# A change to a kernel

A Trainium2 kernel in raw Bass. Each change is traced through the code before it is run; then its result is given, and at the end why.

## The inputs

From the reference program:

~~~python
kernel_name = 'mk_seq_postln_d2_jaxref_r8_320b33'
~~~

The reference program's inputs, by name, type and shape:

~~~text
L0_attn_x: float32 [1, 2048, 128]
L0_attn_wq: float32 [128, 1024]
L0_attn_wk_down: float32 [128, 64]
L0_attn_wv_down: float32 [128, 64]
L0_attn_wk_up: float32 [32, 128]
L0_attn_wv_up: float32 [32, 128]
L0_attn_wo: float32 [1024, 128]
L0_ffn_w_gate: float32 [352, 128]
L0_ffn_w_up: float32 [352, 128]
L0_ffn_w_down: float32 [128, 352]
L1_attn_Wq: float32 [128, 128]
L1_attn_bq: float32 [128]
L1_attn_Wk: float32 [32, 128]
L1_attn_bk: float32 [32]
L1_attn_Wv: float32 [32, 128]
L1_attn_bv: float32 [32]
L1_attn_Wo: float32 [128, 128]
L1_attn_bo: float32 [128]
L1_ffn_gate_w: float32 [128, 8]
L1_ffn_gate_b: float32 [8]
L1_ffn_expert_w: float32 [8, 128, 128]
L1_ffn_expert_b: float32 [8, 128]
~~~

## The kernel

This version passes the check below. Parts that the changes do not touch are left out, as marked.

~~~python
import numpy as np
import concourse.bass as bass
from concourse import mybir
from contextlib import ExitStack
P = 128
T = 2048
D = 128
NT = T // P
QC = 512
NC = T // QC
QT = QC // P
HG = 4
LAT = 32
SHIFT = 3 * LAT
KR = SHIFT + 1
G0, G1 = 2, 4
HD0, HD1 = 128, 8
FF = 352
FB = 16
NE = 8
EPS = 1e-5
NEG = -1e30
VW0, VW1 = 64, 32
EXPONENT = 0x7f800000
NS = 4
NP_RING = 8
LEAD = 1 / 4
QUANT_STAGES = 11
CONST_W = 4 * P + 12
def constants():
    c = np.zeros((P, CONST_W), np.float32)
    i = np.arange(P)
    c[:, 0:P] = np.eye(P)
    c[:, P:2 * P] = np.where(i[:, None] > i[None, :], NEG, 0.0)
    c[:, 2 * P:3 * P] = np.where(i[None, :] > i[:, None], NEG, 0.0)
    for h in range(HG):
        c[:, 3 * P + h] = (i < SHIFT) & ((i % LAT) // HD1 == h)
    c[:, 3 * P + 4:3 * P + 8] = -0.5
    return c
def build(nc, A):
    f32, f32r, bf16, u32 = mybir.dt.float32, mybir.dt.float32r, mybir.dt.bfloat16, mybir.dt.uint32
    ACT, ALU, AX = mybir.ActivationFunctionType, mybir.AluOpType, mybir.AxisListType.X
    ctx = ExitStack()
    with ctx:
        def sb(name, shape, dt=f32):
            return ctx.enter_context(nc.sbuf_tensor(name, shape, dt))
        def flat(x):
            return x.rearrange("p q d -> p (q d)")
        def sem(name):
            return ctx.enter_context(nc.semaphore(name))
        const = sb("const", [P, CONST_W])
        ident, head_mask, minus_half = const[:, 0:P], const[:, 3 * P:3 * P + 4], const[:, 3 * P + 4:3 * P + 8]
        ident_b = sb("ident_b", [P, P], bf16)
        mask_kq = sb("mask_kq", [P, P], bf16)
        mask_qk = sb("mask_qk", [P, P], bf16)
        X = sb("X", [P, NT, D])
        XT = sb("XT", [P, T])
        KO0 = sb("KO0", [KR, G0, T], f32r)
        KO1 = sb("KO1", [KR, G1, T], f32r)
        QO = sb("QO", [KR, 3, HG, QC], f32r)
        QBUF = [QO[:, b, :, :] for b in range(3)] + [KO0[:, 0, :].rearrange("p (h q) -> p h q", h=HG)]
        QB = sb("QB", [SHIFT, QC], f32r)
        V0 = sb("V0", [P, NT, G0, VW0])
        V1 = sb("V1", [P, NT, G1, VW1])
        MP = sb("MP", [P, 4, HG, QT, NC])
        MS = sb("MS", [P, HG * QT])
        MR = sb("MR", [HG * QT, P], f32r)
        PR = sb("PR", [P, NP_RING, QC])
        OS = sb("OS", [P, 2, QC])
        OR = sb("OR", [P, QT, HG])
        ON = sb("ON", [P, QT, D])
        ONT = sb("ONT", [P, G0, QC])
        R = sb("R", [P, QT, D])
        ST = sb("ST", [P, QT, 6])
        MV = sb("MV", [P, QT, 2])
        VE = sb("VE", [P, QT])
        RS = sb("RS", [P, QT])
        wkd = sb("wkd", [P, G0 * LAT])
        wvd = sb("wvd", [P, G0 * LAT])
        wup = sb("wup", [LAT, 2, HD0])
        wupT = sb("wupT", [P, 2, LAT])
        WQF = sb("WQF", [P, G0, P])
        WK3 = sb("WK3", [P, G0, SHIFT])
        WVO = sb("WVO", [P, G0, D])
        wg = sb("wg", [P, 3, D])
        wu = sb("wu", [P, 3, D])
        wd = sb("wd", [P, FF])
        WGT = sb("WGT", [P, FF])
        WUT = sb("WUT", [P, FF])
        WDT = sb("WDT", [P, 3, D])
        NQ = QT * FF
        qa = sb("qa", [P, NQ])
        qc = sb("qc", [P, NQ])
        qs = sb("qs", [P, NQ // FB])
        qr = sb("qr", [P, NQ // FB])
        H = sb("H", [P, QT, FF])
        wq = flat(H[:, :, :])[:, 0:1024]
        wqT = qc[:, 0:1024].rearrange("p (h d) -> p h d", d=D)
        XQ = sb("XQ", [P, QT, D])
        XQT = sb("XQT", [P, QC])
        HQT = sb("HQT", [P, QT, 3, P])
        wo = HQT[:, :, :, :].rearrange("p q j d -> p (q j) d")[:, 0:8, :]
        Wq1, Wo1 = sb("Wq1", [P, D]), sb("Wo1", [P, D])
        Wkv1 = sb("Wkv1", [2 * LAT, D])
        WQ1T, WO1T = sb("WQ1T", [P, D]), sb("WO1T", [P, D])
        WKV1T = sb("WKV1T", [P, 2 * LAT])
        WQ13 = sb("WQ13", [P, G1, SHIFT])
        WK13 = sb("WK13", [P, G1, SHIFT])
        bq3 = sb("bq3", [SHIFT, G1])
        bk3 = sb("bk3", [SHIFT, G1])
        bv_b = sb("bv_b", [P, LAT])
        bo_b = sb("bo_b", [P, D])
        gb_b = sb("gb_b", [P, NE])
        gw = sb("gw", [P, NE])
        ew = sb("ew", [P, NE, D])
        eb = sb("eb", [NE, D])
        X2T = XQT
        ACC, GWT = XQ, HQT[0:NE, :, 0, :]
        TMP = [x[:, 0:NE * D].rearrange("p (e d) -> p e d", e=NE) for x in (qa, qc)]
        OUT = sb("OUT", [P, QT, D])
        UNUSED = sb("UNUSED", [P, 1])
        GL = sb("GL", [P, QT, NE])
        GP = sb("GP", [P, QT, NE])
        G2 = sb("G2", [P, QT, NE])
        GM = sb("GM", [P, QT, 1])
        GS = sb("GS", [P, QT, 1])
        GW = sb("GW", [P, QT, NE])
        ps = ctx.enter_context(nc.psum_tensor("ps", [P, 8, QC], f32))
        OUT_BANKS = (4, 5)
        SCORE_BANKS = (2, 3)
        ld = {n: sem("loaded_" + n) for n in ("x", "attn0", "ffn0", "attn1", "moe", "const")}
        side_full = sem("side_full")
        side_free = [sem(f"side_free{b}") for b in range(NS)]
        shifted = sem("shifted")
        ones_set = sem("ones_set")
        heads_copied = sem("heads_copied")
        made = sem("made")
        chain = sem("chain")
        score_full = sem("score_full")
        exp_done = sem("exp_done")
        pv_done = sem("pv_done")
        out_free = sem("out_free")
        weights_ready = sem("weights_ready")
        q_base = sem("q_base")
        q_ready = sem("q_ready")
        var_ready = sem("var_ready")
        rstd_ready = sem("rstd_ready")
        logits_ready = sem("logits_ready")
        act_out = sem("act_out")
        summed = sem("summed")
        pool_chain = sem("pool_chain")
        tile_out = sem("tile_out")
        stored = sem("stored")
        consts_set = sem("consts_set")
        block = ctx.enter_context(nc.Block())
        def buffer_of(layer, it):
            return it % 3 if layer == 0 else it
        def queries(layer, c, g, it):
            return [("q1" if layer else "q0", g, c, buffer_of(layer, it))]
        def maxima(layer, c, g, it, chunks=None):
            top = c + 1 if layer == 0 else NC
            return [("max", layer, h, q, kc, c, g, buffer_of(layer, it)) for h in range(HG) for q in range(QT)
                    for kc in chunks or range(top)]
        def keys0(c):
            return [("xT", c)] + [("k0", g, c) for g in range(G0)] + [("v0", c)]
        def outs0(c, g):
            return [("out0", b, c, g) for b in range(2)]
        def gaps(text, steps):
            numbers = [int(n) for n in text.split()]
            assert len(numbers) == len(steps)
            return list(zip(numbers, steps))
        def quantised(name, *rest):
            return [(1, (name, *rest, stage)) for stage in range(QUANT_STAGES)]
        def attended0(c):
            return (gaps("4 3 4", [("on0", 1), ("y0", c), ("norm0", c)])
                    + quantised("quant_x", c, 0) + quantised("quant_x", c, 1)
                    + gaps("2 3 1 1 1 1 2 1 1 1", [("xq", c)] + [("gate", q) for q in range(QT)] + [("silu",)]
                           + [("up", q) for q in range(QT)]))
        def rest0(c):
            out = []
            for q in range(QT):
                h = quantised("quant_h", q)
                out += h[:3] + ([(0, ("hqT", q - 1))] if q else []) + h[3:]
            return out + gaps("3 3 4 2 3 1 1 1 1", [("hqT", QT - 1), ("down", c), ("norm1", c), ("x2T", c)]
                              + [("k1", g, c) for g in range(G1)] + [("v1", c)])
        def chunk1(c):
            return (gaps("4 2 4 3 2 3 3 1 1 1 1 0 2 2 0", [("on1", c), ("y1", c), ("norm2", c), ("x3T", c), ("logits", c),
                         ("gate_exp",), ("gate_w",), ("expert", 0, 0), ("expert", 0, 1), ("gwT", c), ("ebias", c),
                         ("sum", 0), ("expert", 1, 0), ("expert", 1, 1), ("sum", 1)])
                    + gaps("2 2 0 2 2 0 4 3", [("expert", 2, 0), ("expert", 2, 1), ("sum", 2), ("expert", 3, 0),
                                               ("expert", 3, 1), ("sum", 3), ("stats", c), ("final", c)]))
        fold = [("wqT", 0), ("wqT", 1), ("wupT",), ("fold_q",), ("fold_o",)]
        ffn_weights = (sum((quantised("quant_w", piece) for piece in range(5)), [])
                       + gaps("1 2 1 1", [("w1T",), ("wgT",), ("wuT",), ("wdT",)]))
        iters0 = [(c, g) for c in range(NC) for g in range(G0)]
        SCALE = (HD0 ** -0.5, HD1 ** -0.5)
        KO = (KO0, KO1)
        VO = (V0, V1)
        MADE = ("row_max", "quant_x", "quant_h", "norm1", "norm2", "gate_w")
        QUANTS = ("quant_x", "quant_h", "quant_w")
        BY_VECTOR = ("norm0", "quant_w", "stats", "final") + MADE
        BY_SCALAR = ("silu", "gate_exp")
        BANKLESS = BY_VECTOR + BY_SCALAR + ("sum",)
        ON_ACT = ("xT", "wqT", "wupT", "fold_q", "fold_o", "v0", "wgT", "wuT", "wdT", "w1T", "on0", "on1", "xq",
                  "gate", "hqT", "x2T", "x3T", "gwT", "shift")
        def key_tiles(layer, c):
            return (c + 1) * QT if layer == 0 else NT
        def first_query(layer, c, kt):
            return max(0, kt - c * QT) * P if layer == 0 else 0
        def interleave(behind, many):
            total = sum(gap for gap, _ in behind)
            scale = min(1, len(many) / total) if behind else 1
            out, taken, at = [], 0, 0
            for gap, step in behind:
                at += gap * scale
                out += many[taken:int(at)] + [step]
                taken = int(at)
            return out + many[taken:]
        def iteration(layer, c, g, beside, behind, urgent, carry, it):
            slots = key_tiles(layer, c) * HG
            early, late = beside[:HG - 1], interleave(behind, beside[HG - 1:])
            for slot in range(slots):
                yield ("scores", layer, c, g, it, slot // HG, slot % HG)
                if slot < HG - 1:
                    yield from early[slot:slot + 1]
                elif slot == HG - 1:
                    yield from carry + urgent
                else:
                    n, m = len(late), slots - HG
                    yield from late[n * (slot - HG) // m:n * (slot - HG + 1) // m]
                    if slot % HG == HG - 1:
                        for h in range(HG):
                            yield ("products", layer, c, g, it, slot // HG - 1, h)
        def last_products(layer, c, g, it):
            return [("products", layer, c, g, it, key_tiles(layer, c) - 1, h) for h in range(HG)]
        def stream(part, with_queries=True):
            out, starts, at, before = [], [], 0, 0
            for entry in part:
                layer, c, g, it = entry[:4]
                todo = maxima(*entry)
                n = len(todo)
                asked = ((keys0(c) if layer == 0 and g == 0 else []) + queries(layer, c, g, it)) if with_queries else []
                lead = before * 2 / 3
                out += [(at - lead + 0.7 * lead * i / len(asked) - 0.1, s) for i, s in enumerate(asked)]
                out += [(at + i, s) for i, s in enumerate(todo)]
                if len(entry) == 4 or NC - 1 in entry[4]:
                    b = buffer_of(layer, it)
                    out += [(at + n - 0.5, ("row_max", layer, c, b)), (at + n + 2.5, ("shift", layer, c, b))]
                starts.append(at)
                at, before = at + n, n
            return sorted(out, key=lambda e: e[0]), starts, at
        def between(out, lo, hi):
            return [s for place, s in out if lo <= place < hi]
        def steps0():
            part = [(0, c, g, i) for i, (c, g) in enumerate(iters0)]
            work, starts, end = stream(part)
            cuts = [a + int((b - a) * LEAD) for a, b in zip(starts[1:], starts[2:] + [end])] + [end + HG, end + HG]
            before = between(work, -1, cuts[0])
            FFN_A, FFN_B = 2 * QUANT_STAGES, 4 * QUANT_STAGES
            yield from before[:1] + fold + before[1:5] + interleave(ffn_weights[:FFN_A], before[5:])
            carry, outs, behind = [], [], ffn_weights[FFN_A:FFN_B]
            cuts = cuts[:-1] + [end + HG]
            for i, (_, c, g, it) in enumerate(part):
                beside = between(work, cuts[i], cuts[i + 1]) if i < len(part) - 1 else []
                if i == len(part) - 1:
                    beside = queries(1, 0, 0, 0) + maxima(1, 0, 0, 0, range(NC - 2))
                yield from iteration(0, c, g, beside, behind, outs, carry, it)
                carry, outs = last_products(0, c, g, it), outs0(c, g)
                behind = attended0(c) if g == G0 - 1 else gaps("4", [("on0", 0)]) + (rest0(c - 1) if c else ffn_weights[FFN_B:])
            yield from carry + outs
            beside = queries(1, 0, 1, 1) + maxima(1, 0, 0, 0, [NC - 2]) + maxima(1, 0, 1, 1, range(NC - 1))
            yield from interleave(attended0(NC - 1) + rest0(NC - 1), beside)
            yield from between(stream([(1, 0, 0, 0, [NC - 1])], False)[0], -1, QC)
        def steps1(c, first, last):
            part = ([(1, c, g, g) for g in range(G1)] + ([] if last else [(1, c + 1, g, g) for g in range(2)]))
            n = len(maxima(*part[0]))
            if first:
                part = [(1, c, 1, 1, [NC - 1])] + part[2:]
                work, starts, end = stream(part)
                work = [e for e in work if e[1][:3] != ("q1", 1, c)]
                till = starts[4] + int(n * LEAD)
                cuts = [i * till // G1 for i in range(G1 + 1)]
                cuts[0] = -1
            else:
                work, starts, end = stream(part)
                cuts = [n * (g + 1) + int(n * LEAD) for g in range(G1 + 1)]
                cuts = [min(cut, end + HG) for cut in cuts]
            carry = [] if first else last_products(1, c, G1 - 1, G1 - 1)
            for g in range(G1):
                outs = [("out1", g - 1)] if g else [] if first else [("out1", G1 - 1)]
                behind = [] if g or first else chunk1(c - 1)
                yield from iteration(1, c, g, between(work, cuts[g], cuts[g + 1]), behind, outs, carry, g)
                carry = last_products(1, c, g, g)
            if last:
                yield from carry + [("out1", G1 - 1)] + interleave(chunk1(c), [])
        def padded(steps):
            steps = list(steps)
            n = sum(is_side(s) for s in steps)
            return steps + [("pad",)] * (-n % NS)
        def is_side(step):
            return step[0] not in ("scores", "products") + BANKLESS
        def name_of(item):
            kind = item[0]
            if kind in ("k0", "k1", "on0", "out0", "hqT", "wqT"):
                return item[:2]
            return (kind, item[3]) if kind == "q0" else (kind,)
        def needs(step):
            kind = step[0]
            if kind == "max":
                _, layer, h, q, kc, c, g, b = step
                return [("q0", b), ("k0", g)] if layer == 0 else [("k1", g)]
            return {"fold_q": [("wqT", 0), ("wqT", 1), ("wupT",)], "fold_o": [("wupT",)],
                    "k0": [("xT",)], "v0": [("xT",)], "q0": [("xT",), ("fold_q",)],
                    "on0": [("out0", 0), ("out0", 1)], "on1": [("out1",)],
                    "y0": [("on0", 0), ("on0", 1), ("fold_o",)], "y1": [("on1",), ("w1T",)],
                    "gate": [("xq",), ("wgT",)], "up": [("wuT",)], "down": [("hqT", q) for q in range(QT)] + [("wdT",)],
                    "k1": [("x2T",), ("w1T",)], "v1": [("x2T",)], "q1": [("x2T",), ("w1T",)],
                    "logits": [("x3T",)], "ebias": [("gwT",)]}.get(kind, [])
        def is_made(step):
            return step[0] in MADE and not (step[0] in QUANTS and step[-1] < QUANT_STAGES - 1)
        def made_for(item):
            kind = item[0]
            return {"shift": ("row_max",), "xq": ("quant_x",), "hqT": ("quant_h", item[-1]), "x2T": ("norm1",), "x3T": ("norm2",),
                    "gwT": ("gate_w",)}.get(kind)
        def name_of_made(step):
            return step[:2] if step[0] == "quant_h" else step[:1]
        def is_zero(value):
            return isinstance(value, int) and value == 0
        class Count:
            def __init__(self, steps):
                kinds = [s[0] for s in steps]
                self.side = sum(is_side(s) for s in steps)
                self.made = sum(is_made(s) for s in steps)
                self.units = kinds.count("scores")
                self.heads = sum(k in ("q0", "k0", "k1") for k in kinds)
                self.rstd = sum(k in ("y0", "down", "y1", "stats") for k in kinds)
                self.acts = sum(k in BY_SCALAR for k in kinds)
                self.logits = kinds.count("logits")
                self.outs = sum(k in ("out0", "out1") for k in kinds)
                self.groups = kinds.count("q0") + kinds.count("q1")
                self.bases = kinds.count("q1")
                self.shifts = kinds.count("shift")
                self.iterations = sum(s[0] == "scores" and s[5:] == (0, 0) for s in steps)
                self.tiles = kinds.count("sum")
                self.chunks = kinds.count("final")
            def plus(self, other, times=1):
                new = Count([])
                new.side = self.side + other.side * times
                new.made = self.made + other.made * times
                new.units = self.units + other.units * times
                new.heads = self.heads + other.heads * times
                new.rstd = self.rstd + other.rstd * times
                new.acts = self.acts + other.acts * times
                new.logits = self.logits + other.logits * times
                new.outs = self.outs + other.outs * times
                new.groups = self.groups + other.groups * times
                new.bases = self.bases + other.bases * times
                new.shifts = self.shifts + other.shifts * times
                new.iterations = self.iterations + other.iterations * times
                new.tiles = self.tiles + other.tiles * times
                new.chunks = self.chunks + other.chunks * times
                return new
        part0 = padded(steps0())
        first1 = padded(steps1(0, True, False))
        n0 = Count(part0)
        n1 = n0.plus(Count(first1))
        loop_steps = Count(padded(steps1(1, False, False)))
        def start_of(c):
            return n1.plus(loop_steps, c - 1)
        def parts(engine, walk):
            walk(part0, Count([]), 0)
            walk(first1, n0, 0)
            with engine.Fori(1, NC - 1) as c:
                walk(padded(steps1(c, False, False)), start_of(c), HG)
            walk(padded(steps1(NC - 1, False, True)), start_of(NC - 1), HG)
        @block.sync
        def _(sp):
            sp.dma_start(const[:, :], A["consts"]).then_inc(ld["const"], 16)
            sp.dma_start(X[:, :, :], A["L0_attn_x"].rearrange("b (t p) d -> p (b t) d", p=P)).then_inc(ld["x"], 16)
            for dst, src in ((wq, A["L0_attn_wq"]), (wkd[:, :], A["L0_attn_wk_down"]),
                             (wvd[:, :], A["L0_attn_wv_down"]), (wup[:, 0, :], A["L0_attn_wk_up"]),
                             (wup[:, 1, :], A["L0_attn_wv_up"]),
                             (wo, A["L0_attn_wo"].rearrange("(h p) d -> p h d", p=P))):
                sp.dma_start(dst, src).then_inc(ld["attn0"], 16)
            for dst, src in ((wg, A["L0_ffn_w_gate"]), (wu, A["L0_ffn_w_up"])):
                sp.dma_start(dst[:, 0:2, :], src[0:2 * P, :].rearrange("(t p) d -> p t d", p=P)).then_inc(ld["ffn0"], 16)
                sp.dma_start(dst[0:FF - 2 * P, 2, :], src[2 * P:FF, :]).then_inc(ld["ffn0"], 16)
            sp.dma_start(wd[:, :], A["L0_ffn_w_down"]).then_inc(ld["ffn0"], 16)
            sp.dma_start(Wq1[:, :], A["L1_attn_Wq"]).then_inc(ld["attn1"], 16)
            sp.dma_start(Wo1[:, :], A["L1_attn_Wo"]).then_inc(ld["attn1"], 16)
            sp.dma_start(Wkv1[0:LAT, :], A["L1_attn_Wk"]).then_inc(ld["attn1"], 16)
            sp.dma_start(Wkv1[LAT:2 * LAT, :], A["L1_attn_Wv"]).then_inc(ld["attn1"], 16)
            for r in range(3):
                sp.dma_start(bq3[r * LAT:(r + 1) * LAT, :],
                             A["L1_attn_bq"].rearrange("(g r) -> r g", g=G1), allow_slow_non_contiguous=True).then_inc(ld["attn1"], 16)
                for j in range(HG):
                    sp.dma_start(bk3[r * LAT + j * HD1:r * LAT + (j + 1) * HD1, :],
                                 A["L1_attn_bk"].rearrange("(g r) -> r g", g=G1), allow_slow_non_contiguous=True).then_inc(ld["attn1"], 16)
            for dst, name, n in ((bv_b, "L1_attn_bv", LAT), (bo_b, "L1_attn_bo", D)):
                sp.dma_start(dst[:, :], A[name].rearrange("(a n) -> a n", a=1).broadcast_to([P, n])).then_inc(ld["attn1"], 16)
            sp.dma_start(gb_b[:, :], A["L1_ffn_gate_b"].rearrange("(a n) -> a n", a=1).broadcast_to([P, NE])).then_inc(ld["moe"], 16)
# ... lines 402 to 405 left out
            def walk(steps, n, lag):
                k, chunks = 0, 0
                for step in steps:
# ... lines 409 to 412 left out
                    elif step[0] == "final":
                        chunks += 1
                        sp.wait_ge(tile_out, n.chunks + chunks)
                        c = step[1]
                        to = out_v[:, c * QT:(c + 1) * QT, :] if isinstance(c, int) else out_v[:, bass.ds(c * QT, QT), :]
                        sp.dma_start(to, OUT[:, :, :]).then_inc(stored, 16)
                    k += is_side(step)
            parts(sp, walk)
            sp.wait_ge(stored, 16 * (NC + 1))
        N_ATTN1 = 16 * (4 + 3 * (1 + HG) + 2)
        @block.tensor
        def _(pe):
            def side_item(item, n, k):
# ... lines 426 to 449 left out
                elif kind in ("k0", "k1"):
                    g, c = item[1:]
                    w = WK3 if kind == "k0" else WK13
                    last = nc.tensor.matmul(bank[0:SHIFT, :], w[:, g, :], XT[:, c * QC:(c + 1) * QC],
                                            start=True, stop=True)
                elif kind == "v0":
# ... lines 456 to 477 left out
                elif kind == "q0":
                    g, c, _ = item[1:]
                    last = nc.tensor.matmul(bank[:, :], WQF[:, g, :], XT[:, c * QC:(c + 1) * QC],
                                            start=True, stop=True)
                elif kind == "q1":
                    g, c, _ = item[1:]
                    src = XT[:, c * QC:(c + 1) * QC] if isinstance(c, int) else XT[:, bass.ds(c * QC, QC)]
                    last = nc.tensor.matmul(bank[0:SHIFT, :], WQ13[:, g, :], src, start=True, stop=True)
                elif kind == "max":
                    layer, h, q, kc, c, g, par = item[1:]
                    n = (q + 1) * P if layer == 0 and kc == c else QC
                    causal = layer == 0 and kc == c
                    last = nc.tensor.matmul(bank[:, 0:n], QBUF[par][0:SHIFT, h, q * P:(q + 1) * P],
                                            KO[layer][0:SHIFT, g, kc * QC:kc * QC + n], start=True, stop=not causal)
                    if causal:
                        last = nc.tensor.matmul(bank[:, n - P:n], ident_b[:, :], mask_qk[:, :], start=False, stop=True)
                elif kind == "shift":
                    last = nc.tensor.transpose(bank[0:HG * QT, 0:P], MS[:, :], ident)
# ... lines 496 to 556 left out
            def scores(step, n, u):
                _, layer, c, g, it, kt, h = step
                nb = SCORE_BANKS[layer]
                q0 = first_query(layer, c, kt)
                causal = layer == 0 and kt >= c * QT
                pe.wait_ge(exp_done, n.units + 4 + max(0, u + 1 - nb))
                dst = ps[:, 8 - nb + u % nb, :]
                m = nc.tensor.matmul(dst[:, q0:QC], KO[layer][:, g, kt * P:(kt + 1) * P], QBUF[buffer_of(layer, it)][:, h, q0:QC],
                                     start=True, stop=not causal)
                if causal:
                    m = nc.tensor.matmul(dst[:, q0:q0 + P], ident_b[:, :], mask_kq[:, :], start=False, stop=True)
                m.then_inc(score_full, 1)
            def products(step, n, u, outs):
                _, layer, c, g, it, kt, h = step
                q0 = first_query(layer, c, kt)
                if kt == 0 and h == 0 and not (layer == 0 and it == 0):
                    pe.wait_ge(out_free, n.outs + outs)
                pe.wait_ge(exp_done, n.units + u + 5)
                if layer == 0:
                    dst = ps[(h % 2) * VW0:(h % 2 + 1) * VW0, OUT_BANKS[h // 2], q0:QC]
                else:
                    dst = ps[h * VW1:(h + 1) * VW1, OUT_BANKS[0], q0:QC]
                nc.tensor.matmul(dst, VO[layer][:, kt, g, :], PR[:, u % NP_RING, q0:QC],
                                 start=kt == 0, stop=kt == key_tiles(layer, c) - 1).then_inc(pv_done, 1)
            q_at = {}
            def walk(steps, n, lag):
                k, u, p, made_here, outs, groups, its = 0, 0, -lag, 0, 0, 0, 0
                at, made_at = {}, {}
                if not is_zero(n.side):
                    for j in range(NS):
                        pe.wait_ge(side_free[j], n.side // NS + 1)
                for step in steps:
# ... lines 589 to 594 left out
                    if kind == "products":
                        products(step, n, p, outs)
                        p += 1
                        continue
                    for name in needs(step):
                        if name in at:
                            j = at[name]
                            pe.wait_ge(side_free[j % NS], n.side // NS + j // NS + 2)
                            if kind == "max":
                                del at[name]
                    if kind == "scores":
                        if step[5:] == (0, 0):
                            if is_zero(n.units) and its == 0:
                                pe.wait_ge(ones_set, 1)
                            its += 1
# ... lines 610 to 615 left out
                    if kind in ("out0", "out1"):
                        outs += 1
                        pe.wait_ge(out_free, n.outs + outs)
                    if kind in ("q0", "q1"):
                        groups += 1
                        q_at[step[3]] = n.groups + groups
                    if kind == "max" and step[7] in q_at:
                        pe.wait_ge(q_ready, q_at.pop(step[7]))
                    if step == ("wqT", 0):
# ... lines 625 to 639 left out
        def _(act):
            def copy(out, in_):
                return nc.scalar.activation(out, in_, ACT.Copy)
            def side_item(item, n, k, lag):
# ... lines 644 to 647 left out
                def full():
                    act.wait_ge(side_full, n.side + k + 1)
                if kind in ("out0", "out1"):
                    b = OUT_BANKS[item[1]] if kind == "out0" else OUT_BANKS[0]
                    if kind == "out1" or item[1] == 0:
                        act.wait_ge(pv_done, n.units + NP_RING - lag + pv_at[0])
                    copy(OS[:, item[1] % 2, :], ps[:, b, :]).then_inc(out_free, 1)
                if kind in ("q0", "k0", "k1"):
                    full()
                    if kind != "q0":
                        dst = KO[kind == "k1"][0:SHIFT, item[1], item[2] * QC:(item[2] + 1) * QC]
                    if kind == "q0":
                        for h in range(HG):
# ... lines 661 to 674 left out
                full()
                if kind == "xT" or kind == "x2T":
                    i = copy(XT[:, item[1] * QC:(item[1] + 1) * QC], bank)
                elif kind == "wqT":
                    i = copy(wqT[:, 4 * item[1]:4 * item[1] + 4, :], tiles)
# ... lines 680 to 695 left out
                elif kind == "w1T":
                    act.wait_ge(ld["attn1"], N_ATTN1)
                    copy(WO1T[:, :], bank[:, P:2 * P])
                    copy(WKV1T[:, :], bank[:, 2 * P:2 * P + 2 * LAT])
                    for g in range(G1):
                        for r in range(3):
                            copy(WQ13[:, g, r * LAT:(r + 1) * LAT], bank[:, g * LAT:(g + 1) * LAT])
# ... lines 703 to 724 left out
            def walk(steps, n, lag):
                k, u, logits = 0, 0, 0
                pv_at[0] = shifts_at[0] = heads_at[0] = 0
                for step in steps:
                    kind = step[0]
                    if kind == "scores":
                        _, layer, c, g, it, kt, h = step
                        q0 = first_query(layer, c, kt)
                        nb = SCORE_BANKS[layer]
                        act.wait_ge(score_full, n.units + u + 1)
                        act.wait_ge(pv_done, n.units + u + 1)
                        nc.scalar.activation(PR[:, u % NP_RING, q0:QC], ps[:, 8 - nb + u % nb, q0:QC], ACT.Exp,
                                             scale=SCALE[layer]).then_inc(exp_done, 1)
                        u += 1
# ... lines 739 to 754 left out
            def pv_seen(steps, step):
                return 1 + sum(s[0] == "products" for s in steps[:[s is step for s in steps].index(True)])
# ... lines 757 to 759 left out
        def _(pool):
# ... lines 761 to 775 left out
            def rstd(n):
                pool.wait_ge(var_ready, n)
                nc.gpsimd.tensor_tensor(RS[:, :], VE[:, :], minus_half, ALU.pow).then_inc(rstd_ready, 1)
            def masked(n, par):
                pool.wait_ge(q_base, n)
                nc.gpsimd.tensor_tensor(QBUF[par][0:SHIFT, 0, :], QB[:, :].bitcast(f32),
                                        head_mask[0:SHIFT, 0:1].broadcast_to([SHIFT, QC]), ALU.mult)
                for h in range(1, HG):
                    m = nc.gpsimd.tensor_scalar(QBUF[par][0:SHIFT, h, :], QB[:, :].bitcast(f32), head_mask[0:SHIFT, h:h + 1],
                                                1.0, ALU.mult, ALU.mult)
                m.then_inc(q_ready, 1)
            def sum_experts(q, links):
                t = TMP[q % 2]
                for w in (4, 2, 1):
                    links = links + 1
                    nc.gpsimd.tensor_tensor(t[:, 0:w, :], t[:, 0:w, :], t[:, w:2 * w, :], ALU.add).then_inc(pool_chain, 1)
                    pool.wait_ge(pool_chain, links)
                nc.gpsimd.tensor_tensor(ACC[:, q, :], ACC[:, q, :], t[:, 0, :], ALU.add).then_inc(summed, 1)
                return links
            def walk(steps, n, lag):
                k, rs, bases, tiles = 0, 0, 0, 0
                for step in steps:
                    kind = step[0]
                    if kind in ("y0", "y1", "down", "stats"):
                        rs += 1
                        rstd(n.rstd + rs)
                    if kind == "q1":
                        bases += 1
                        masked(n.bases + bases, step[3])
# ... lines 805 to 815 left out
        def _(dve):
            v = nc.vector
            S = {"links": 0}
            def link(ins):
                S["links"] += 1
                ins.then_inc(chain, 1)
                dve.wait_ge(chain, S["links"])
            def quantise(stage, out, src, rows, width, end):
                nb = width // FB
                s, a, t = src, qa[0:rows, 0:width], qc[0:rows, 0:width]
                sc, rc = qs[0:rows, 0:nb], qr[0:rows, 0:nb]
                blk = lambda x: x.rearrange("p (n b) -> p n b", b=FB)
                bc = lambda x: x.unsqueeze(2).broadcast_to([rows, nb, FB])
                if S["links"]:
                    dve.wait_ge(chain, S["links"])
                if stage == 0:
                    i = v.tensor_reduce(sc, blk(s), AX, ALU.max, apply_absolute_value=True)
                elif stage == 1:
                    i = v.tensor_scalar(sc, sc, 1.0 / 6.0, 1e-12, ALU.mult, ALU.max)
                elif stage == 2:
                    i = v.reciprocal(rc, sc)
# ... lines 837 to 842 left out
                elif stage == 6:
                    i = v.tensor_scalar(t, t, 1.0, 0.75 * 2 ** 23, ALU.max, ALU.mult)
                elif stage == 7:
                    i = v.tensor_tensor(a, a, t, ALU.add)
                elif stage == 8:
                    i = v.tensor_tensor(a, a, t, ALU.subtract)
                elif stage == 9:
                    i = v.tensor_tensor(blk(out), blk(a), bc(sc), ALU.mult)
                if stage < QUANT_STAGES - 1:
                    S["links"] += 1
                    i.then_inc(chain, 1)
                elif end is not None:
                    v.engine_nop().then_inc(end, 1)
            def statistics(src, out):
                for q in range(QT):
                    i = v.bn_stats(ST[:, q, :], src[:, q, :])
                link(i)
                for q in range(QT):
                    i = v.bn_aggr(MV[:, q, :], ST[:, q, :])
                link(i)
                v.tensor_scalar(VE[:, :], MV[:, :, 1], EPS, None, ALU.add).then_inc(var_ready, 1)
            def normalise(out, src, rstd):
                dve.wait_ge(rstd_ready, rstd)
                for q in range(QT):
                    i = v.tensor_scalar(out[:, q, :], src[:, q, :], MV[:, q, 0:1], RS[:, q:q + 1], ALU.subtract, ALU.mult)
                return i
            def tails(dst, tail, bank, bias=None):
                lo = slice(tail * LAT, (tail + 1) * LAT)
                if bias is None:
                    return v.tensor_tensor(dst[lo, :], bank[lo, :], dst[lo, :].bitcast(f32), ALU.subtract)
                return v.scalar_tensor_tensor(dst[lo, :], bank[lo, :], bias[lo, :], dst[lo, :].bitcast(f32), ALU.add,
                                              ALU.subtract)
            def chunk_of(c):
                return X[:, c * QT:(c + 1) * QT, :] if isinstance(c, int) else X[:, bass.ds(c * QT, QT), :]
            def gate_weights(acts):
                bc = lambda x: x.broadcast_to([P, QT, NE])
                dve.wait_ge(act_out, acts)
                link(v.tensor_reduce(GS[:, :, :], GP[:, :, :], AX, ALU.add))
                link(v.reciprocal(GM[:, :, :], GS[:, :, :]))
                link(v.tensor_tensor(G2[:, :, :], GP[:, :, :], bc(GM[:, :, :]), ALU.mult))
                link(v.scalar_tensor_tensor(GW[:, :, :], G2[:, :, :], 0.1, G2[:, :, :], ALU.is_ge, ALU.mult))
                link(v.tensor_reduce(GS[:, :, :], GW[:, :, :], AX, ALU.add))
                link(v.scalar_tensor_tensor(GM[:, :, :], GS[:, :, :], 0.0, GS[:, :, :], ALU.is_equal, ALU.add))
                link(v.reciprocal(GS[:, :, :], GM[:, :, :]))
                return v.tensor_tensor(GW[:, :, :], GW[:, :, :], bc(GS[:, :, :]), ALU.mult)
            def side_item(item, n, k, cnt):
# ... lines 889 to 901 left out
                elif kind in ("k0", "k1"):
                    tails(KO[kind == "k1"][0:SHIFT, item[1], item[2] * QC:(item[2] + 1) * QC], 1, bank,
                          bk3[:, item[1]:item[1] + 1] if kind == "k1" else None).then_inc(free, 1)
                elif kind == "q1":
                    g = item[1]
                    if cnt.groups > 1 or not is_zero(n.groups):
                        dve.wait_ge(q_ready, n.groups + cnt.groups - 1)
                    link(v.tensor_scalar(QB[:, :], bank[0:SHIFT, :], bq3[:, g:g + 1], None, ALU.add))
# ... lines 910 to 912 left out
                elif kind == "v1":
                    for g in range(G1):
                        i = v.tensor_tensor(V1[:, item[1] * QT:(item[1] + 1) * QT, g, 0:HD1],
                                            bank[:, 0:P].rearrange("p (t g l) -> p t g l", t=QT, g=G1)[:, :, g, :],
                                            bv_b[:, g * HD1:(g + 1) * HD1].unsqueeze(1).broadcast_to([P, QT, HD1]), ALU.add)
                    i.then_inc(free, 1)
                elif kind == "max":
                    _, layer, h, q, kc, c, g, par = item
                    w = (q + 1) * P if layer == 0 and kc == c else QC
                    v.tensor_reduce(MP[:, par, h, q, kc:kc + 1], bank[:, 0:w], AX, ALU.max).then_inc(free, 1)
                elif kind == "up":
                    q = item[1]
# ... lines 925 to 931 left out
            def chunk_item(item, bank, tiles, free, n, cnt):
# ... lines 933 to 956 left out
                elif kind == "logits":
                    bc = lambda x: x.broadcast_to([P, QT, NE])
                    link(v.tensor_tensor(GL[:, :, :], bank[:, 0:QT * NE].rearrange("p (q e) -> p q e", e=NE),
                                         gb_b[:, :].unsqueeze(1).broadcast_to([P, QT, NE]), ALU.add))
                    v.engine_nop().then_inc(free, 1)
                    link(v.tensor_reduce(GM[:, :, :], GL[:, :, :], AX, ALU.max))
                    v.tensor_tensor(GL[:, :, :], GL[:, :, :], bc(GM[:, :, :]), ALU.subtract).then_inc(logits_ready, 1)
                elif kind == "ebias":
# ... lines 965 to 972 left out
            def quantise_weights(piece, stage):
                if piece == 0 and stage == 0:
                    dve.wait_ge(ld["ffn0"], 16 * 5)
                if piece == 4 and stage == 0:
                    dve.wait_ge(ld["attn1"], N_ATTN1)
                    dve.wait_ge(ld["moe"], 64)
# ... lines 979 to 987 left out
            def bankless(step, n, cnt):
                kind = step[0]
                rstd = n.rstd + cnt.rstd
                if kind == "row_max":
                    _, layer, c, b = step
                    top = c + 1 if layer == 0 else NC
                    v.tensor_reduce(MS[:, :], MP[:, b, :, :, 0:top].rearrange("p h q k -> p (h q) k"), AX, ALU.max,
                                    negate=True).then_inc(made, 1)
                elif kind == "norm0":
# ... lines 997 to 1020 left out
            def walk(steps, n, lag):
# ... lines 1022 to 1026 left out
                for step in steps:
# ... lines 1028 to 1030 left out
                    if kind in ("q0", "k0", "k1"):
                        cnt.heads += 1
                    if kind in ("q0", "q1"):
                        cnt.groups += 1
                    if kind in BY_SCALAR:
# ... lines 1036 to 1040 left out
                    mine = kind not in ON_ACT
                    if kind in QUANTS and step[-1] > 0:
                        bankless(step, n, cnt)
                        continue
                    if mine and own is not None and not (kind == "max" and own_kind == "max"):
                        dve.wait_ge(side_free[own % NS], n.side // NS + own // NS + 2)
                        own = None
# ... lines 1048 to 1071 left out
_INS = ['L0_attn_x', 'L0_attn_wq', 'L0_attn_wk_down', 'L0_attn_wv_down', 'L0_attn_wk_up', 'L0_attn_wv_up',
# ... lines 1073 to 1075 left out
def kernel(**inputs):
    import concourse.bacc as bacc
    from concourse.bass_utils import run_bass_kernel_spmd
    nc = bacc.Bacc("TRN2", target_bir_lowering=False, num_devices=1)
    arrays = {name: np.ascontiguousarray(inputs[name]) for name in _INS}
    arrays["consts"] = constants()
    A = {name: nc.dram_tensor("in_" + name, a.shape, mybir.dt.from_np(a.dtype), kind="ExternalInput").ap()
         for name, a in arrays.items()}
    A["out"] = nc.dram_tensor("result", (1, T, D), mybir.dt.float32, kind="ExternalOutput").ap()
    build(nc, A)
    r = run_bass_kernel_spmd(nc, [{"in_" + name: a for name, a in arrays.items()}], core_ids=[0])
    return r.results[0]["result"]
~~~

## The check

Each version is built for the chip and then run in the instruction-level simulator with its race detector on. The run must end, and the outputs must be finite and agree with the reference within bounds. A version can fail by a data race, a semaphore race, a deadlock, NaN or inf, wrong values, a read of memory that it has not written, or a refusal by the build. The simulator fills memory that was never written with NaN and refuses most reads of bytes that still belong to an earlier tile.

## Change 1, to the kernel above

~~~diff
--- before.py
+++ after.py
@@ -24,7 +24,8 @@
 EXPONENT = 0x7f800000
 NS = 4
 NP_RING = 8
-LEAD = 1 / 4
+LEAD = 3 / 8
+LEAD1 = 5 / 16
 QUANT_STAGES = 11
 CONST_W = 4 * P + 12
 def constants():
@@ -192,6 +193,7 @@
         fold = [("wqT", 0), ("wqT", 1), ("wupT",), ("fold_q",), ("fold_o",)]
         ffn_weights = (sum((quantised("quant_w", piece) for piece in range(5)), [])
                        + gaps("1 2 1 1", [("w1T",), ("wgT",), ("wuT",), ("wdT",)]))
+        SIDE_BY_SIDE = (P // VW0, P // VW1)
         iters0 = [(c, g) for c in range(NC) for g in range(G0)]
         SCALE = (HD0 ** -0.5, HD1 ** -0.5)
         KO = (KO0, KO1)
@@ -216,9 +218,9 @@
                 out += many[taken:int(at)] + [step]
                 taken = int(at)
             return out + many[taken:]
-        def iteration(layer, c, g, beside, behind, urgent, carry, it):
+        def iteration(layer, c, g, beside, behind, urgent, carry, it, begun=[]):
             slots = key_tiles(layer, c) * HG
-            early, late = beside[:HG - 1], interleave(behind, beside[HG - 1:])
+            early, late = beside[:HG - 1], begun + interleave(behind, beside[HG - 1:])
             for slot in range(slots):
                 yield ("scores", layer, c, g, it, slot // HG, slot % HG)
                 if slot < HG - 1:
@@ -228,8 +230,8 @@
                 else:
                     n, m = len(late), slots - HG
                     yield from late[n * (slot - HG) // m:n * (slot - HG + 1) // m]
-                    if slot % HG == HG - 1:
-                        for h in range(HG):
+                    if (slot + 1) % SIDE_BY_SIDE[layer] == 0:
+                        for h in range(slot % HG + 1 - SIDE_BY_SIDE[layer], slot % HG + 1):
                             yield ("products", layer, c, g, it, slot // HG - 1, h)
         def last_products(layer, c, g, it):
             return [("products", layer, c, g, it, key_tiles(layer, c) - 1, h) for h in range(HG)]
@@ -249,6 +251,7 @@
                 starts.append(at)
                 at, before = at + n, n
             return sorted(out, key=lambda e: e[0]), starts, at
+        BEGUN = 8
         def between(out, lo, hi):
             return [s for place, s in out if lo <= place < hi]
         def steps0():
@@ -258,19 +261,22 @@
             before = between(work, -1, cuts[0])
             FFN_A, FFN_B = 2 * QUANT_STAGES, 4 * QUANT_STAGES
             yield from before[:1] + fold + before[1:5] + interleave(ffn_weights[:FFN_A], before[5:])
-            carry, outs, behind = [], [], ffn_weights[FFN_A:FFN_B]
+            carry, outs, behind, begun = [], [], ffn_weights[FFN_A:FFN_B], []
             cuts = cuts[:-1] + [end + HG]
             for i, (_, c, g, it) in enumerate(part):
                 beside = between(work, cuts[i], cuts[i + 1]) if i < len(part) - 1 else []
                 if i == len(part) - 1:
-                    beside = queries(1, 0, 0, 0) + maxima(1, 0, 0, 0, range(NC - 2))
-                yield from iteration(0, c, g, beside, behind, outs, carry, it)
+                    begun = [step for _, step in behind[1:QUANT_STAGES]]
+                    beside = queries(1, 0, 0, 0) + begun[:HG - 2] + maxima(1, 0, 0, 0, range(NC - 2))
+                    begun, behind = begun[HG - 2:], behind[:1] + behind[QUANT_STAGES:]
+                yield from iteration(0, c, g, beside, behind, outs, carry, it, begun)
                 carry, outs = last_products(0, c, g, it), outs0(c, g)
                 behind = attended0(c) if g == G0 - 1 else gaps("4", [("on0", 0)]) + (rest0(c - 1) if c else ffn_weights[FFN_B:])
             yield from carry + outs
             beside = queries(1, 0, 1, 1) + maxima(1, 0, 0, 0, [NC - 2]) + maxima(1, 0, 1, 1, range(NC - 1))
             yield from interleave(attended0(NC - 1) + rest0(NC - 1), beside)
-            yield from between(stream([(1, 0, 0, 0, [NC - 1])], False)[0], -1, QC)
+            work, starts, _ = stream([(1, 0, 0, 0, [NC - 1]), (1, 0, 1, 1, [NC - 1])], False)
+            yield from between(work, -1, starts[1] + BEGUN)
         def steps1(c, first, last):
             part = ([(1, c, g, g) for g in range(G1)] + ([] if last else [(1, c + 1, g, g) for g in range(2)]))
             n = len(maxima(*part[0]))
@@ -278,12 +284,12 @@
                 part = [(1, c, 1, 1, [NC - 1])] + part[2:]
                 work, starts, end = stream(part)
                 work = [e for e in work if e[1][:3] != ("q1", 1, c)]
-                till = starts[4] + int(n * LEAD)
+                till = starts[4] + int(n * LEAD1)
                 cuts = [i * till // G1 for i in range(G1 + 1)]
-                cuts[0] = -1
+                cuts[0] = BEGUN
             else:
                 work, starts, end = stream(part)
-                cuts = [n * (g + 1) + int(n * LEAD) for g in range(G1 + 1)]
+                cuts = [n * (g + 1) + int(n * LEAD1) for g in range(G1 + 1)]
                 cuts = [min(cut, end + HG) for cut in cuts]
             carry = [] if first else last_products(1, c, G1 - 1, G1 - 1)
             for g in range(G1):
~~~

### Trace

1. Hunks in order.
 - `LEAD` goes from 1/4 to 3/8 (layer 0 cuts), and `LEAD1 = 5/16` is new (layer 1 cuts).
 - `SIDE_BY_SIDE` is (2, 4).
 - `iteration` gains `begun`, placed at the head of `late`. Products come in groups of 2 (layer 0) or 4 (layer 1), touching PR, banks 4 and 5, `pv_done`, `exp_done`.
 - `BEGUN = 8` is new.
 - `steps0` moves ten `quant_h` stages earlier in the last iteration, touching qa, qc, qs, qr, and its tail also emits 8 more maxima of layer 1 group 1.
 - `steps1` sets `cuts[0] = BEGUN` and uses `LEAD1`, which decides which q1, max, row_max and shift steps are emitted.

2. Products pairing. Is any product lost or too early? Layer 0, slot 5: `range(1+1-2, 2)` gives h 0, 1 for kt 0. Slot 7 gives h 2, 3. Slots 13 and 15 of iteration 0 give kt 2. Layer 1 keeps groups of four. Product p waits `exp_done >= n.units + u + 5`, whose score precedes it on PE. Exp u needs product u-8, now issued no later than before. The out0 steps run at slot 3, ahead of the first new product at slot 5, which also waits on `out_free`. Heads 0 and 1 occupy partitions 0-63 and 64-127 of bank 4; the Trainium skill states that `first_mm` clears only the quadrants a matmul writes, so the two starts do not disturb each other. Order and count hold.

3. LEAD. A query is placed at `at - lead + ...` with `lead = before * 2 / 3`. For a g=1 entry `asked` is only its q0, so it sits at one third of the preceding entry's span, less 0.1. The old cut at 1/4 lay before that point; 3/8 lies after it. So q0 of entry i+3 now falls into iteration i when i is even. `buffer_of` is `it % 3`, so entry i+3 shares its buffer with entry i, whose scores run in that same iteration. Does q0 come after the last score?

4. Iteration 0 (16 slots). Cuts are 22 and 44; q0 of entry 3 is at 42.57. In range: 22 maxima, row_max, shift, four entry-2 queries and this q0, 29 in all; 26 remain after `early`. `behind` has 22 steps of gap 1, so `late` has 48, four per slot. The last four are max 41, max 42, q0, max 43, all after the score of slot 15. On ACT, q0 then follows the exp of slot 15, which waited `score_full`, so the old buffer has been read. Iteration 0 is safe.

5. Iteration 2 (c=1, g=0, 32 slots, buffer 2). Starts are 0, 16, 32, 64, 96, 144. `cuts[2]` = 64+12 = 76 and `cuts[3]` = 96+18 = 114. In range: 20 maxima of entry 3, 18 of entry 4, row_max at 95.5, shift at 98.5, four queries of entry 4 (77.55 to 86.5; 74.57 is too early), and q0 of entry 5 at 144-32-0.1 = 111.9. That makes 45, of which 42 go to `many`, with q0 at index 39 and two maxima behind it.

6. `behind` there is `attended0(0)`: 3 + 22 + 10 = 35 steps, gaps 11 + 22 + 14 = 47, scale 42/47 = 0.8936. up 0 lands at 44 × 0.8936 = 39.3, so it follows 39 of `many`. up 1 lands at 40.2, so q0 stands just before it. Ahead of q0 are 39 + 32 = 71 items, so its index in `late` is 71 of 77. Slot 30 takes `77*26//28` = 71 up to `77*27//28` = 74. So q0 of entry 5 is emitted in slot 30, before the score of slot 31 (kt 7, h 3).

7. Buffer 5 % 3 = 2, and slot 31 reads `QBUF[buffer_of(layer, it)][:, h, q0:QC]` with it = 2: the same buffer. PE order is score 30, q0, up 1, a max, score 31. ACT order is exp 30, the q0 copies after `full()`, then exp 31. Does any wait make the copies follow score 31? ACT's `score_full` wait for it belongs to the later exp 31. Score 31 waits only `exp_done` for exp 29, and PE has taken two more side steps, fewer than the four that would force a wait on q0's bank. The PE read and the ACT write are unordered. The copy's destination and any extra waits lie in left-out lines of `side_item` and `walk`; a count of products already issued, as in `pv_seen`, could not cover a score not yet issued. The Trainium skill says that engines run independently and are ordered only by semaphores.

8. Iteration 4, for comparison: 61 side entries, 58 in `many`, n = 93, m = 44, scale 1. The last batch is late[90:93] = q0, max, max, all after the last score. Only iteration 2 slips, by one slot.

9. `begun` in iteration 7: `behind[0]` is on0 and `behind[1:11]` are stages 0 to 9 of quant_h 0. Two go to `early` after q1, eight lead `late`, and `behind[11:]` starts at stage 10. The stage order survives, and H was produced in iteration 6. No fault in the printed lines.

10. Tail and first steps1. The stream has 16 maxima for group 0 and 16 for group 1; `starts[1] + BEGUN` = 24 emits group 0's row_max and shift and 8 maxima of group 1. In `steps1` first, `between(work, 8, ...)` resumes at maximum 8, so those match. But are queries below 8 lost? `part[1]` is (1, 0, 2, 2), with before = 16 and lead 10.67, so its q1 lies at 16 - 10.67 - 0.1 = 5.23. That is below `cuts[0] = BEGUN`, and the tail stream has `with_queries=False` while steps0 lists only groups 0 and 1. The old `cuts[0] = -1` kept it. So q1 of group 2, chunk 0, is never emitted.

11. Consequence of step 10: counts come from the emitted steps, so nothing hangs; the maxima of layer 1 wait for their queries only where their buffer is in `q_at`. Group 2 of chunk 0 would use layer 0's old queries in QBUF[2], which are finite. Its first 512 rows would then be wrong.

12. Weighing. Step 7 is met in layer 0, under the race detector, before layer 1 starts, and the missing q1 would only show in the final comparison. The first failure should be a data race on QBUF[2] between the score of iteration 2, slot 31, and the q0 copy for entry 5. If an unseen wait orders that copy, wrong values from the dropped q1 are next.

Verdict before the run: it fails with a data race (chance of passing: 5 in 100).

### Result

The version failed with a data race.

~~~text
RaceCondition: Single-core race (core 0)
READ(QO) without proper synchronization with prior op WRITE(QO) which is Activation instruction #150, but this READ is only synchronized with Activation instructions through #145.
Prior Instruction I-9185 : ACT Activation out=[dt.float32r@QO_set+5632:[[6144, 32], [1, 512]]] in=[dt.float32@ps_set+394752:[[4096, 32], [1, 512]], 0, 1, 0] func=ActivationFunctionType.Copy  update:S[heads_copied]++1
Current Instruction I-999 :  PE Matmult wait:S[exp_done]>=66 out=[dt.float32@ps_set+3968:[[4096, 128], [1, 128]]] in=[dt.float32r@QO_set+6016:[[6144, 97], [1, 128]], dt.float32r@KO0_set+896:[[4096, 97], [1, 128]]] start_tensor_calc=True stop_tensor_calc=False tile_size=(128, 128) tile_position=(0, 0) 
~~~

## Trying a fix

Step 7 found it: the READ at QO+6016 waiting `exp_done`>=66 is score 31 of iteration 2; the WRITE at QO+5632 is entry 5's q0 copy. Layer 0's `lead` must place queries beyond the 3/8 cut. Step 10's dropped q1 must survive `BEGUN`.

~~~diff
--- before.py
+++ after.py
@@ -243,5 +243,5 @@
                 n = len(todo)
                 asked = ((keys0(c) if layer == 0 and g == 0 else []) + queries(layer, c, g, it)) if with_queries else []
-                lead = before * 2 / 3
+                lead = before * (2 / 3 if layer else 3 / 5)
                 out += [(at - lead + 0.7 * lead * i / len(asked) - 0.1, s) for i, s in enumerate(asked)]
                 out += [(at + i, s) for i, s in enumerate(todo)]
@@ -284,8 +284,8 @@
                 part = [(1, c, 1, 1, [NC - 1])] + part[2:]
                 work, starts, end = stream(part)
-                work = [e for e in work if e[1][:3] != ("q1", 1, c)]
+                work = [e for e in work if e[1][:3] != ("q1", 1, c) and (e[0] >= BEGUN or e[1][0] == "q1")]
                 till = starts[4] + int(n * LEAD1)
                 cuts = [i * till // G1 for i in range(G1 + 1)]
-                cuts[0] = BEGUN
+                cuts[0] = -1
             else:
                 work, starts, end = stream(part)
~~~

Layer 0's earliest query now sits at 0.4 of the preceding span less 0.1: 6.3, 12.7, 19.1 and 25.5 against cuts at 6, 12, 18 and 24. Each overwrite therefore follows the old buffer's last score. Group 2's q1 returns while the eight maxima stay unrepeated. It now comes in slot 0, on a buffer last read in iteration 5. The remaining risk is a left-out wait that depends on the exact interleaving. Chance of passing: 77 in 100.

The patched version passed the check.

The patched version passed the check; it was not run on a chip. The patch cures the race: layer 0's refills of `QBUF` now follow the last score on the buffer. It keeps `LEAD = 3 / 8` and gives up lead, 3/5 instead of 2/3 of the preceding span. A `LEAD` below 1/3 was another place for the cure. No run tested the q1 hunk alone, so its need rests on the printed code.

## Why change 1 failed

The rule comes from the code and the Trainium skill: engines run independently and only semaphores order them, so a refill has to be ordered after the last score that reads the old buffer. Here that holds when its step comes after that score, because the exp of the score waits `score_full` on ACT before the copy. Before the change the cut at 1/4 of a span lay ahead of q0's place at 1/3, which kept q0 in the next iteration. A chip could be harmed, since the score can read the queries of entry 5, three iterations ahead (not run).

The trace in hindsight. The forecast was right. Steps 5 to 7 decided it and hold. Step 7 rested on left-out copy lines and waits; the message settles them, naming the write to buffer 2 and synchronization only through Activation #145. Step 8 recounts too: late[90:93] follows the last score of iteration 4. Steps 10 and 11 name a second fault, the dropped q1 of group 2. The printed code supports the drop, but its wrong values were not run. The patched version lacks it: its filter keeps that q1 and drops the maxima already issued.

To carry over. When a scheduling fraction in a generated instruction stream changes, recompute which iteration each buffer refill lands in, and check that it comes after the last reader of the buffer it reuses. When a cut is raised, check that no step placed below it is dropped.
